# A change to a kernel

A Trainium2 kernel in raw Bass. Each change is traced through the code before it is run; then its result is given, and at the end why.

## The inputs

From the reference program:

~~~python
kernel_name = 'mk_gnn_resnorm_d2_gnn_r32_97d25c'
~~~

The reference program's inputs, by name, type and shape:

~~~text
x: float32 [3125, 256]
src: int32 [50000]
dst: int32 [50000]
edge_weight: float32 [50000]
L0_gnn_W: float32 [512, 256]
L0_gnn_b: float32 [256]
L1_gnn_Wl0: float32 [256, 256]
L1_gnn_Wr0: float32 [256, 256]
L1_gnn_att0: float32 [8, 32]
L1_gnn_b0: float32 [256]
L1_gnn_Wl1: float32 [256, 256]
L1_gnn_Wr1: float32 [256, 256]
L1_gnn_att1: float32 [8, 32]
L1_gnn_b1: float32 [256]
~~~

## The kernel

This version passes the check below. Parts that the changes do not touch are left out, as marked.

~~~python
import concourse.bass as bass
from concourse import mybir
from contextlib import ExitStack
FP32 = mybir.dt.float32
BF16 = mybir.dt.bfloat16
I32 = mybir.dt.int32
ALU = mybir.AluOpType
ACT = mybir.ActivationFunctionType
AX = mybir.AxisListType.X
P = 128
N, D, H, E = 3125, 256, 8, 50000
C = D // H
NT = -(-N // P)
# ... lines 14 to 19 left out
NI = -(-(NB + NT - 1) // CHUNKS) * CHUNKS
RUN = NI // CHUNKS
G = 4
# ... lines 23 to 27 left out
XW = D + H
RW = D + 2 * H
# ... lines 30 to 34 left out
PIECES = 5
# ... lines 36 to 40 left out
    def __init__(self, eng, sem, base=0):
        self.eng, self.sem, self.n = eng, sem, base
# ... lines 43 to 48 left out
def build(nc, x, src, dst, edge_weight, W0, b0, gat, out):
    top = ExitStack()
    def sb(name, shape, dt):
        return top.enter_context(nc.sbuf_tensor(name, shape, dt))
# ... lines 53 to 56 left out
    def piece(k):
        return slice(k * (NT // PIECES), (k + 1) * (NT // PIECES))
    def tiles_at(eng, at, count, most):
        return nc.values_load_multi_w_load_instructions(JROW[0:1, bass.ds(at, count)], (eng.engine,), min_val=0, max_val=most,
                                                        skip_runtime_bounds_check_because="a count of tile boundaries, of which there are most")[1]
    stage_no = [0]
    def stage():
# ... lines 64 to 71 left out
        def sem(name):
            sems.append(nc.alloc_semaphore(name=f"s{k}_{name}"))
            return sems[-1]
        ps = lambda name, shape: ctx.enter_context(nc.psum_tensor(f"p{k}_{name}", shape, FP32))
        return ctx, sem, ps
    with top:
# ... lines 78 to 85 left out
        tab_d = dram("gather_table", [NP, XW], FP32)
        spill_d = dram("gathered", [NG, P, G * RW], FP32)
        sum_d = dram("chunk_summary", [P, 5], FP32)
        carry_d = dram("chunk_carry", [2, P], FP32)
        iota_row = sb("iota_row", [P, P], FP32)
        iota_p = sb("iota_p", [P, 1], FP32)
        ident = sb("ident", [P, P], FP32)
        before = sb("before", [P, P], FP32)
        ones = sb("ones", [P, P], FP32)
        step_no = sb("step_no", [P, G], FP32)
        tile_no = sb("tile_no", [P, NT], FP32)
        X = sb("X", [P, NT * D], FP32)
        Xv = X[:, :].rearrange("p (t d) -> p t d", d=D)
# ... lines 99 to 105 stand in the diff
        WGT = sb("WGT", [P, NI], FP32)
        RESET = sb("RESET", [P, NI], FP32)
        MASK = sb("MASK", [P, NI], FP32)
        START = sb("START", [P, NI], FP32)
        SRCI = sb("SRCI", [P, NI], I32)
        POSI = sb("POSI", [P, NI], I32)
        JROW = sb("JROW", [1, NI + 2 * P], I32)
        FIRST = sb("FIRST", [P, 2, P], FP32)
        arena = sb("arena", [P, 5 * NI * H + 8], FP32)
        SC = arena[:, 0:NI * H]
        SELF = arena[:, NI * H:2 * NI * H]
        EX = arena[:, 2 * NI * H:4 * NI * H]
        RST = arena[:, 4 * NI * H:5 * NI * H + 1]
# ... lines 119 to 125 stand in the diff
        T = work[:, 2 * G * XW:].rearrange("p (s w) -> p s w", s=2)
        GIDX = sb("GIDX", [P, 8, G], I32)
        ctx, sem, ps = stage()
        with ctx:
            M = node[:, 0:NT * EB]
# ... lines 131 to 164 left out
            pad_set, loaded, x_loaded = sem("pad_set"), sem("loaded"), sem("x_loaded")
# ... lines 166 to 171 left out
            with nc.Block() as block:
                @block.sync
                def _(sp):
# ... lines 175 to 181 left out
                    sp.dma_start(Xv[:, 0:NT - 1, :], x[0:(NT - 1) * P, :].rearrange("(t p) d -> p t d", p=P)).then_inc(x_loaded, 16)
                    sp.dma_start(Xv[0:TAIL, NT - 1, :], x[(NT - 1) * P:N, :]).then_inc(x_loaded, 16)
# ... lines 184 to 203 left out
                def _(pool):
# ... lines 205 to 220 left out
                    for row, flat in ((PS, src_d), (PD, dst_d), (PV2, prev_d), (PW, w_d), (PP, pos_d)):
                        for g in range(G):
                            pool.indirect_dma_start(row[:, g, :], None, flat[:, :],
                                                    bass.IndirectOffsetOnAxis(BIX[0:IR, g:g + 1], 0)).then_inc(rows_in, 16)
                @block.vector
                def _(dve):
# ... lines 227 to 244 left out
                    link(dve.tensor_tensor(Mv, BK.unsqueeze(1).broadcast_to([P, NT, EB]),
                                           tile_no[:, :].unsqueeze(2).broadcast_to([P, NT, EB]), ALU.is_equal))
# ... lines 247 to 251 left out
                    link(dve.tensor_tensor(RT, ends, CD[:, 0:NT], ALU.subtract))
# ... lines 253 to 258 left out
                    link(dve.scalar_tensor_tensor(OFF, psum_off[:, 0:NT], -1.0, CD[:, 0:NT], ALU.add, ALU.subtract))
# ... lines 260 to 267 left out
                    link(dve.tensor_tensor(BNDv, BNDv, tile_no[:, 1:NT].unsqueeze(1).broadcast_to([P, 2, NJ]), ALU.add))
# ... lines 269 to 271 left out
                    dve.tensor_tensor(BF, step_no[:, :], JC[:, 0:G], ALU.subtract).then_inc(steps_ready, 1)
# ... lines 273 to 280 left out
                    link(dve.tensor_tensor(VBv, VBv, tile_no[:, 1:NT].unsqueeze(1).broadcast_to([P, 2, NJ]), ALU.add))
# ... lines 282 to 287 left out
                    for g in range(G):
                        ins = dve.tensor_scalar(LC[:, g, :], PD[:, g, :], J128[0:IR, g:g + 1], None, ALU.subtract)
# ... lines 290 to 308 left out
                def _(pe):
                    pe.wait_ge(counts_ready, 1)
                    pe.matmul(psum_off[:, 0:NT], before[:, :], RT, start=True, stop=False)
                    pe.matmul(psum_off[:, 0:NT], ones[:, :], CD[:, 0:NT], start=False, stop=True)
                    pe.matmul(psum_bnd[:, 0:2 * NJ], ones[:, :], CD[:, 1:1 + 2 * NJ], start=True, stop=True).then_inc(sums_ready, 1)
                    pe.wait_ge(rows_ready, 1)
                    for k, row in enumerate((PV2, PS, PP, PW, RS, MK, NS)):
                        if k >= 4:
                            pe.wait_ge(evac, k - 3)
                        for g in range(G):
                            ins = pe.transpose(psum_tr[k % 4][:, g * IR:(g + 1) * IR], row[:, g, :], ident[0:IR, 0:IR])
# ... lines 320 to 329 stand in the diff
                    for r in range(RUN):
                        b = r // 4
                        if b >= 4 and r % 4 == 0:
                            pe.wait_ge(scan_ev, b - 3)
                        ins = pe.transpose(psum_tr[b % 4][:, (r % 4) * P:(r % 4 + 1) * P],
# ... lines 335 to 340 stand in the diff
                    dve.memset(RST[:, NI * H:], 0.0)
# ... lines 342 to 371 stand in the diff
            expd = [ps(f"expd{k}", [P, 2, 512]) for k in range(2)]
            loc_in = [sem(f"loc_in{k}") for k in range(2)]
            hot_ready, exp_ready, u_ready, idx_ready = sem("hot_ready"), sem("exp_ready"), sem("u_ready"), sem("idx_ready")
            scattered = [sem(f"scattered{k}") for k in range(4)]
            turns = NG // 4
            with nc.Block() as block:
# ... lines 378 to 382 left out
                def _(sp):
                    def body(it):
                        for s in range(4):
                            q = 4 * it + s
                            if it is not 0 or s > 1:
                                sp.wait_ge(hot_ready, q - 1)
                            sp.dma_start(LBC[:, s % 2, :], loc_d[bass.ds(G * q, G), :].rearrange("g q -> (g q)").rearrange("(a n) -> a n", a=1)
                                         .broadcast_to([P, G * P])).then_inc(loc_in[s % 2], 16)
                    quads(sp, body)
                @block.vector
                def _(dve):
                    def body(it):
                        for s in range(4):
# ... lines 396 to 399 left out
                            dve.tensor_scalar(OHT[:, s % 2, :], LBC[:, s % 2, :], iota_p[:, 0:1], None, ALU.is_equal).then_inc(hot_ready, 1)
                            if it is not 0:
                                dve.wait_ge(scattered[s], 64 * it)
                            dve.tensor_copy(U[:, s, :, D], SRCI[:, bass.ds(G * q, G)])
                            dve.tensor_copy(GIDX[:, s, :], POSI[:, bass.ds(G * q, G)]).then_inc(idx_ready, 1)
                    quads(dve, body)
                @block.tensor
                def _(pe):
                    def body(it):
                        for s in range(4):
                            q = 4 * it + s
                            pe.wait_ge(hot_ready, q + 1)
# ... lines 412 to 420 stand in the diff
                def _(act):
                    def body(it):
                        for s in range(4):
                            q = 4 * it + s
# ... lines 425 to 428 left out
                            for g in range(G):
                                ins = act.activation(U[:, s, g, 0:D], expd[s % 2][:, g // 2, (g % 2) * D:(g % 2 + 1) * D], ACT.Copy,
                                                     scale=WGT[:, bass.ds(G * q + g, 1)])
# ... lines 432 to 434 left out
                def _(pool):
                    def body(it):
                        for s in range(4):
                            q = 4 * it + s
                            pool.wait_ge(u_ready, q + 1)
                            pool.nop(nofuse=True)
                            for g in range(G):
                                pool.indirect_dma_start(sup_d[:, :], bass.IndirectOffsetOnAxis(GIDX[:, s, g:g + 1], 0), U[:, s, g, :], None,
                                                        bounds_check=EP - 1, oob_is_err=False).then_inc(scattered[s], 16)
                    quads(pool, body)
                    for s in range(4):
                        pool.wait_ge(scattered[s], 64 * turns)
        ctx, sem, ps = stage()
        with ctx:
# ... lines 449 to 456 left out
            with nc.Block() as block:
                def visits(eng, one):
                    for s in range(4):
                        one(s, s, 0, s)
                    with eng.Fori(1, turns) as it:
                        for s in range(4):
                            one(4 * it + s, s, it, 4)
                    for v in range(4 * turns, VS):
                        one(v, v % 4, turns, 4)
                @block.sync
                def _(sp):
                    def one(v, s, turn, past):
                        j = sp.value_load(JROW[0:1, bass.ds(NI + v, 1)], min_val=0, max_val=NJ)
                        m = group_of(v - j, EB // G - 1)
                        if past == 4:
                            sp.wait_ge(sum_ready, v - 3)
                        sp.dma_start(U[:, s], sup_rows[bass.ds(m, 1)].rearrange("a p g w -> (a p) g w")).then_inc(rows_in[s], 16)
                    visits(sp, one)
                @block.gpsimd
                def _(pool):
                    pool.memset(SUP, 0.0).then_inc(cleared, 1)
                @block.vector
                def _(dve):
                    def hots(v, s, turn, past):
# ... lines 481 to 483 left out
                        dve.tensor_tensor(LS[:, s % 2, :], U[:, s, :, D], FIRST[:, 0, bass.ds(v, 1)].broadcast_to([P, G]), ALU.subtract).then_inc(loc_ready, 1)
                        dve.wait_ge(loc_ready, v + 1)
                        dve.tensor_tensor(OH[:, s % 2], iota_row[:, :].unsqueeze(1).broadcast_to([P, G, P]),
                                          LS[:, s % 2, :].unsqueeze(2).broadcast_to([P, G, P]), ALU.is_equal).then_inc(hot_ready, 1)
                    def add(v, s, past):
                        j = dve.value_load(JROW[0:1, bass.ds(NI + v, 1)], min_val=0, max_val=NJ)
# ... lines 490 to 492 left out
                        dve.tensor_tensor(SUP[:, bass.ds(j, 1), :], SUP[:, bass.ds(j, 1), :], sums[s][:, 0:D].unsqueeze(1), ALU.add).then_inc(added, 1)
                    def one(v, s, turn, past):
# ... lines 495 to 499 left out
                    visits(dve, one)
# ... lines 501 to 503 left out
                def _(pe):
                    def one(v, s, turn, past):
                        pe.wait_ge(hot_ready, v + 1)
                        if past == 4:
                            pe.wait_ge(added, v - 3)
                        for g in range(G):
                            ins = pe.matmul(sums[s][:, 0:D], OH[:, s % 2, g, :], U[:, s, g, 0:D], start=(g == 0), stop=(g == G - 1))
                        ins.then_inc(sum_ready, 1)
                    visits(pe, one)
        WB = sb("WB", [P, 4 * D], FP32)
        VEC = sb("VEC", [P, 3, D], FP32)
        STATS = sb("STATS", [P, NT, 8], FP32)
        MOM = sb("MOM", [P, NT, 2], FP32)
        RSTD = sb("RSTD", [P, NT, 2], FP32)
        x1_d = dram("x1", [NP, D], FP32)
        X1 = arena[:, 0:NT * D].rearrange("p (t d) -> p t d", d=D)
        def lagged(eng, one, drain):
            for t in range(4):
                one(t, t, 0)
            with eng.Fori(1, NT // 4 - 1) as it:
                for s in range(4):
                    one(4 * it + s, s, it)
            for t in range((NT // 4 - 1) * 4, NT + drain):
                one(t, t % 4, t // 4)
        def exists(t, k=0):
            return not isinstance(t, int) or 0 <= t + k < NT
# ... lines 530 to 533 left out
        def layernorm(dve, moments, rooted, chain, count, normed, summed=None):
            link = Chain(dve, chain, count)
            for t in range(NT):
                if summed is not None and t % (NT // PIECES) == 0:
                    dve.wait_ge(summed, t // (NT // PIECES) + 1)
                ins = dve.bn_stats(STATS[:, t, 0:6], Xv[:, t, :])
# ... lines 540 to 546 left out
            for t in range(NT):
                ins = dve.tensor_scalar(Xv[:, t, :], Xv[:, t, :], MOM[:, t, 0:1], RSTD[:, t, 1:2], ALU.subtract, ALU.mult)
                if (t + 1) % (NT // PIECES) == 0:
                    ins.then_inc(normed, 1)
        ctx, sem, ps = stage()
        with ctx:
# ... lines 553 to 558 left out
            with nc.Block() as block:
                @block.sync
                def _(sp):
                    sp.dma_start(WB[:, :].rearrange("p (k n) -> p k n", k=4), W0.rearrange("(k p) n -> p k n", p=P)).then_inc(w_in, 16)
                    sp.dma_start(VEC[:, 0, :], b0.rearrange("(a n) -> a n", a=1).broadcast_to([P, D])).then_inc(w_in, 16)
                    for k in range(PIECES):
                        sp.wait_ge(normed, k + 1)
                        sp.dma_start(x1_d[:, :].rearrange("(t p) d -> p t d", p=P)[:, piece(k)], Xv[:, piece(k)]).then_inc(stored, 16)
                    sp.wait_ge(stored, 16 * PIECES)
                @block.gpsimd
                def _(pool):
                    pool.memset(gath[:, 12 * D:], 0.0)
                    def one(t, s, turn):
                        if past(t, 4):
                            pool.wait_ge(transposed, t - 3)
                        pool.tensor_copy(XS[:, s, 0:D].unsqueeze(1), Xv[:, bass.ds(t, 1), :])
                        pool.tensor_copy(XS[:, s, D:2 * D].unsqueeze(1), SUP[:, bass.ds(t, 1), :]).then_inc(copied, 1)
                    lagged(pool, one, 0)
                @block.scalar
                def _(act):
                    def one(t, s, turn):
                        act.wait_ge(transposed, t + 1)
                        if past(t, 2):
                            act.wait_ge(product, t - 1)
                        act.activation(XT[:, s % 2, :], psum_t[s % 2][:, :], ACT.Copy).then_inc(evacuated, 1)
                    lagged(act, one, 0)
                    act.wait_ge(moments, 1)
                    act.activation(RSTD[:, :, 0], MOM[:, :, 1], ACT.Sqrt).then_inc(rooted, 1)
                @block.tensor
                def _(pe):
# ... lines 589 to 595 left out
                    def one(t, s, turn):
                        if exists(t, 1):
# ... lines 598 to 607 left out
                    lagged(pe, one, 0)
                @block.vector
                def _(dve):
                    dve.wait_ge(w_in, 32)
                    def one(q, s, turn):
                        s = s % 2
                        link = Chain(dve, chain, 2 * q)
                        dve.wait_ge(product, q + 1)
                        link(dve.tensor_tensor(O[:, s, :], psum_o[s][:, 0:D], VEC[:, 0, :], ALU.add))
                        dve.wait_ge(transposed, q + 1)
                        link(dve.scalar_tensor_tensor(Xv[:, bass.ds(q, 1), :], O[:, s, :].unsqueeze(1), 0.0, Xv[:, bass.ds(q, 1), :], ALU.max, ALU.add))
                    lagged(dve, one, 0)
                    layernorm(dve, moments, rooted, chain, 2 * NT, normed)
        for layer, (Wl, Wr, att, bias) in enumerate(gat):
            ctx, sem, ps = stage()
            with ctx:
                psum_t = [ps(f"t{k}", [P, 512]) for k in range(2)]
                psum_o = [ps(f"o{k}", [P, 512]) for k in range(2)]
                w_in, copied, transposed, evacuated, product, att_ready, rows_copied = (
                    sem("w_in"), sem("copied"), sem("transposed"), sem("evacuated"), sem("product"), sem("att_ready"), sem("rows_copied"))
# ... lines 628 to 638 stand in the diff
                with nc.Block() as block:
                    @block.sync
                    def _(sp):
                        WBv = WB[:, :].rearrange("p (k n) -> p k n", k=2)
                        sp.dma_start(WBv[:, :, 0:D], Wl.rearrange("(k p) n -> p k n", p=P)).then_inc(w_in, 16)
# ... lines 644 to 646 left out
                        def one(t, s, turn):
                            sp.wait_ge(linear, t + 1)
                            sp.dma_start(tab_d[bass.ds(P * t, P), :], LR[:, s, 0, 0:XW]).then_inc(rows_stored[s], 16)
                        lagged(sp, one, 0)
# ... lines 651 to 653 left out
                    def _(pool):
                        def copy(t, s):
                            if past(t, 4):
                                pool.wait_ge(transposed, t - 3)
                            pool.tensor_copy(XS[:, s, 0:D].unsqueeze(1), Xv[:, bass.ds(t, 1), :]).then_inc(copied, 1)
# ... lines 659 to 677 stand in the diff
                            act.wait_ge(transposed, t + 1)
                            if past(t, 2):
                                act.wait_ge(product, t - 1)
                            act.activation(XT[:, s % 2, 0:D], psum_t[s % 2][:, 0:D], ACT.Copy).then_inc(evacuated, 1)
                        def one(t, s, turn):
                            if exists(t, 1):
                                evacuate(t + 1, (s + 1) % 4)
# ... lines 685 to 704 stand in the diff
                            pe.wait_ge(copied, t + 1)
                            if past(t, 2):
                                pe.wait_ge(evacuated, t - 1)
                            for k in range(2):
                                ins = pe.transpose(psum_t[s % 2][:, k * P:(k + 1) * P], XS[:, s, k * P:(k + 1) * P], ident[:, :])
                            ins.then_inc(transposed, 1)
                        def one(t, s, turn):
                            if exists(t, 1):
# ... lines 713 to 722 left out
                        lagged(pe, one, 0)
                    @block.vector
                    def _(dve):
# ... lines 726 to 730 left out
                        def one(t, s, turn):
                            now, prev = exists(t), past(t, 1)
                            o = (s - 1) % 4
                            if now:
# ... lines 735 to 737 left out
                                dve.tensor_tensor(LIN, LR[:, s, :, 0:D], VEC[:, 1, :].unsqueeze(1).broadcast_to([P, 2, D]),
# ... lines 739 to 741 left out
                                dve.tensor_tensor(ZR[:, s % 2, :], LR[:, s, 0, 0:D], LR[:, s, 1, 0:D], ALU.add).then_inc(z_ready, 1)
                            if prev:
# ... lines 744 to 748 left out
                                dve.tensor_tensor(S8[:, 1, :], LR[:, o, 0, D:D + H], LR[:, o, 1, D:D + H], ALU.add).then_inc(sums_ready, 1)
                            if now:
                                dve.wait_ge(lin_ready, t + 1)
                                dve.tensor_reduce(LR[:, s, :, D:D + H], LIN.rearrange("p k (h c) -> p k h c", c=C), AX, ALU.add).then_inc(linear, 1)
                                dve.wait_ge(z_ready, t + 1)
                                dve.scalar_tensor_tensor(ZR[:, s % 2, :], ZR[:, s % 2, :], 0.0, VEC[:, 2, :], ALU.max, ALU.mult).then_inc(relu_ready, 1)
                            if prev:
                                dve.wait_ge(sums_ready, t)
                                dve.tensor_tensor(LR[:, o, 1, D + H:RW], S8[:, 0, :], S8[:, 1, :], ALU.add).then_inc(self_ready, 1)
                        lagged(dve, one, 1)
            ctx, sem, ps = stage()
            with ctx:
                expd = [ps(f"expd{k}", [P, G, 512]) for k in range(2)]
# ... lines 762 to 768 left out
                GATH2 = EX[:, 0:4 * G * RW].rearrange("p (s g w) -> p s g w", s=4, g=G)
                def ring(s):
                    return GATH[:, s] if s < 4 else GATH2[:, s - 4]
                with nc.Block() as block:
# ... lines 773 to 777 left out
                    def _(pool):
                        def body(it):
                            for s in range(RING):
                                q = RING * it + s
                                pool.wait_ge(idx_ready, q + 1)
                                pool.nop(nofuse=True)
                                for g in range(G):
                                    pool.indirect_dma_start(ring(s)[:, g, 0:XW], None, tab_d[:, :],
                                                            bass.IndirectOffsetOnAxis(GIDX[:, s, g:g + 1], 0)).then_inc(gathered[s], 16)
                        quads(pool, body)
                    @block.sync
                    def _(sp):
                        def spill(q, s, turn):
                            sp.wait_ge(gathered[s], 64 * (turn + 1))
                            sp.dma_start(spill_d[bass.ds(q, 1), :, :].rearrange("a p w -> (a p) w"), ring(s).rearrange("p g w -> p (g w)")).then_inc(spilled[s], 16)
                        def body(it):
                            for s in range(RING):
# ... lines 795 to 797 left out
                                sp.dma_start(LBC[:, s % 4, :], loc_d[bass.ds(G * q, G), :].rearrange("g q -> (g q)")
# ... lines 799 to 808 left out
                    def _(pe):
                        def body(it):
                            for s in range(RING):
                                q = RING * it + s
                                pe.wait_ge(hot_ready, q + 1)
                                if not (it is 0 and s < 2):
# ... lines 815 to 823 stand in the diff
                    def _(dve):
                        Zv = Z.rearrange("p s (g w) -> p s g w", g=G)
                        Tv = T.rearrange("p s (g h c) -> p s g h c", g=G, h=H)
                        def hots(q, s2, s4, turn4, first):
# ... lines 828 to 830 left out
                            dve.tensor_scalar(OHT[:, s2, :], LBC[:, s4, :], iota_p[:, 0:1], None, ALU.is_equal).then_inc(hot_ready, 1)
                        def add(q, s8, turn8, first):
# ... lines 833 to 836 left out
                            dve.tensor_tensor(Zv[:, s8 % 2], expd[s8 % 2][:, :, 0:XW], ring(s8)[:, :, 0:XW], ALU.add).then_inc(z_ready, 1)
                        def score(q, s2):
                            dve.wait_ge(relu_ready, 2 * q + 2)
                            TR = Tv[:, s2, :, :, 0:C]
                            dve.tensor_tensor(TR, TR, VEC[:, 2, :].rearrange("p (h c) -> p h c", h=H).unsqueeze(1).broadcast_to([P, G, H, C]),
                                              ALU.mult).then_inc(weighted, 1)
                            dve.wait_ge(weighted, q + 1)
                            dve.tensor_reduce(SC[:, bass.ds(G * H * q, G * H)], T[:, s2, :].rearrange("p (g c) -> p g c", c=C + 1),
# ... lines 845 to 860 left out
                    def _(act):
                        Zv = Z.rearrange("p s (g w) -> p s g w", g=G)
                        Tv = T.rearrange("p s (g h c) -> p s g h c", g=G, h=H)
                        def body(it, ahead=True):
                            for s in range(RING):
# ... lines 866 to 869 left out
                                act.activation(SELF[:, bass.ds(G * H * q, G * H)].rearrange("p (g h) -> p g h", g=G),
                                               expd[s % 2][:, :, XW:RW], ACT.Copy).then_inc(self_ready, 1)
                                act.activation(Tv[:, s % 2, :, :, 0:C], Zv[:, s % 2, :, 0:D].rearrange("p g (h c) -> p g h c", h=H),
                                               ACT.Relu).then_inc(relu_ready, 1)
                                act.activation(Tv[:, s % 2, :, :, C], Zv[:, s % 2, :, D:XW], ACT.Copy).then_inc(relu_ready, 1)
                                if ahead:
                                    act.wait_ge(gathered[s], 64 * (it + 1))
                                    act.wait_ge(spilled[s], 16 * (it + 1))
                                    act.activation(GIDX[:, s, :], SRCI[:, bass.ds(G * (q + RING), G)], ACT.Copy).then_inc(idx_ready, 1)
                        for s in range(RING):
                            act.activation(GIDX[:, s, :], SRCI[:, G * s:G * (s + 1)], ACT.Copy).then_inc(idx_ready, 1)
# ... lines 881 to 885 left out
            with ctx:
# ... lines 887 to 904 left out
                with nc.Block() as block:
                    @block.vector
                    def _(dve):
                        link = Chain(dve, chain)
                        for r in (slice(0, HALF), slice(HALF, RUN)):
                            FWr = rkh(FW)[:, :, r]
                            link(dve.tensor_tensor(FWr, krh(SC)[:, :, r], krh(SELF)[:, :, r], ALU.max))
                            dve.tensor_tensor(FWr, FWr, krh1(MASK[:, :])[:, :, r].unsqueeze(3).broadcast_to([P, CHUNKS, FWr.shape[2], H]),
# ... lines 913 to 936 left out
                        for k, arr in enumerate((SC, SELF)):
                            dve.wait_ge(barred, k + 1)
                            dve.tensor_tensor(krh(arr), krh(arr), rkh(FW), ALU.subtract).then_inc(shifted, 1)
                    @block.gpsimd
                    def _(pool):
                        pool.memset(ACC, 0.0)
                        pool.wait_ge(masked, 2)
                        for arr, add in ((SC, MASK), (SELF, START)):
                            arr3 = arr.rearrange("p (i h) -> p i h", h=H)
                            pool.tensor_tensor(arr3, arr3, add[:, :].unsqueeze(2).broadcast_to([P, NI, H]), ALU.add).then_inc(barred, 1)
# ... lines 947 to 967 left out
                    def _(act):
                        for dst_buf, full, done in ((D1, to_rows, rows_ev), (FW, to_cols, cols_ev)):
                            for b in range(BANKS):
                                n = min(4, RUN - 4 * b) * P
                                act.wait_ge(full, b + 1)
                                act.activation(dst_buf[:, b * 4 * P:b * 4 * P + n], psum_f[b % 4][:, 0:n], ACT.Copy).then_inc(done, 1)
                        EXv = EX.rearrange("p (i w) -> p i w", w=2 * H)
                        act.wait_ge(shifted, 2)
                        for k, arr in enumerate((SC, SELF)):
                            act.activation(EXv[:, :, k * H:(k + 1) * H], arr.rearrange("p (i h) -> p i h", h=H), ACT.Exp)
# ... lines 978 to 993 left out
            with ctx:
# ... lines 995 to 1003 left out
                EXv = EX.rearrange("p (i w) -> p i w", w=2 * H)
                with nc.Block() as block:
# ... lines 1006 to 1009 left out
                    def visit(eng, v):
                        j = eng.value_load(JROW[0:1, bass.ds(NI + P + v, 1)], min_val=0, max_val=NJ)
                        return j, group_of(v - j, NG - 1)
                    def weigh(eng, s, g0, g1):
                        V = GATH[:, s, g0:g1, 0:D].rearrange("p g (h c) -> p g h c", h=H)
                        return eng.tensor_tensor(V, V, GATH[:, s, g0:g1, D:D + H].unsqueeze(3).broadcast_to([P, g1 - g0, H, C]), ALU.mult)
                    @block.sync
                    def _(sp):
                        def body(it):
                            for s in range(4):
                                v = 4 * it + s
                                j, q = visit(sp, v)
                                if it is not 0:
                                    sp.wait_ge(sum_ready, v - 3)
                                sp.dma_start(GATH[:, s].rearrange("p g w -> p (g w)"), spill_d[bass.ds(q, 1), :, :].rearrange("a p w -> (a p) w")).then_inc(rows_in[s], 16)
                        quads(sp, body)
                    @block.gpsimd
                    def _(pool):
                        def body(it):
                            for s in range(4):
                                pool.wait_ge(appended, 4 * it + s + 1)
                                weigh(pool, s, 0, PG).then_inc(weighted, 1)
                        quads(pool, body)
                    @block.scalar
                    def _(act):
                        def body(it):
                            for s in range(4):
                                v = 4 * it + s
                                j, q = visit(act, v)
                                if it is not 0:
                                    act.wait_ge(loc_ready, v - 3)
                                act.activation(LD[:, s, :], DSTM[:, bass.ds(G * q, G)], ACT.Copy).then_inc(dst_ready, 1)
                                act.wait_ge(rows_in[s], 16 * (it + 1))
                                act.activation(GATH[:, s, :, D:RW], EXv[:, bass.ds(G * q, G), :], ACT.Copy).then_inc(appended, 1)
                        quads(act, body)
                    @block.tensor
                    def _(pe):
                        def body(it):
                            for s in range(4):
# ... lines 1049 to 1054 left out
                                for g in range(G):
                                    ins = pe.matmul(sums[s][:, 0:RW], OH[:, s % 2, g, :], GATH[:, s, g, :], start=(g == 0), stop=(g == G - 1))
# ... lines 1057 to 1059 left out
                    def _(dve):
                        def hots(v, s, it, first):
# ... lines 1062 to 1064 left out
                            dve.tensor_tensor(LS[:, s % 2, :], LD[:, s, :], FIRST[:, 1, bass.ds(v, 1)].broadcast_to([P, G]),
                                              ALU.subtract).then_inc(loc_ready, 1)
# ... lines 1067 to 1069 left out
                            dve.tensor_tensor(OH[:, s % 2], iota_row[:, :].unsqueeze(1).broadcast_to([P, G, P]),
                                              LS[:, s % 2, :].unsqueeze(2).broadcast_to([P, G, P]), ALU.is_equal).then_inc(hot_ready, 1)
                        def add(v, s, first):
                            j = dve.value_load(JROW[0:1, bass.ds(NI + P + v, 1)], min_val=0, max_val=NJ)
# ... lines 1074 to 1076 left out
                            dve.tensor_tensor(ACC[:, bass.ds(j, 1), :], ACC[:, bass.ds(j, 1), :], sums[s][:, 0:RW].unsqueeze(1), ALU.add).then_inc(added, 1)
# ... lines 1078 to 1087 left out
            with ctx:
                XL = EX[:, 0:NT * D].rearrange("p (t d) -> p t d", d=D)
# ... lines 1090 to 1092 left out
                rows_in = [sem(f"rows_in{k}") for k in range(PIECES)]
                chain, own_ready, gelu_in, gelu_ready = sem("chain"), sem("own_ready"), sem("gelu_in"), sem("gelu_ready")
                def by_head(a):
                    return a.unsqueeze(3).broadcast_to([P, NT // PIECES, H, C])
                def split(a):
                    return a.rearrange("p t (h c) -> p t h c", h=H)
                with nc.Block() as block:
                    @block.sync
                    def _(sp):
                        for k in range(PIECES):
                            sp.dma_start(XL[:, piece(k)], tab_d[:, 0:D].rearrange("(t p) d -> p t d", p=P)[:, piece(k)]).then_inc(rows_in[k], 16)
                        if layer == len(gat) - 1:
                            sp.dma_start(X1, x1_d[:, :].rearrange("(t p) d -> p t d", p=P)).then_inc(x1_in, 16)
                            sp.wait_ge(x1_in, 16)
                    @block.gpsimd
                    def _(pool):
                        pool.wait_ge(chain, 2)
                        for k in range(PIECES):
                            pool.wait_ge(rows_in[k], 16)
                            pool.tensor_tensor(split(XL[:, piece(k)]), split(XL[:, piece(k)]), by_head(SW[:, piece(k)]), ALU.mult).then_inc(own_ready, 1)
                        for k in range(PIECES):
                            pool.wait_ge(gelu_ready, k + 1)
                            pool.tensor_tensor(Xv[:, piece(k)], Xv[:, piece(k)], XL[:, piece(k)], ALU.add)
                    @block.vector
                    def _(dve):
# ... lines 1118 to 1123 left out
                        for k in range(PIECES):
# ... lines 1125 to 1128 left out
                            dve.tensor_tensor(Y, Y, VEC[:, 0, :].unsqueeze(1).broadcast_to([P, NT // PIECES, D]), ALU.add).then_inc(gelu_in, 1)
                    @block.scalar
                    def _(act):
                        for k in range(PIECES):
                            act.wait_ge(gelu_in, k + 1)
                            act.activation(XL[:, piece(k)], XL[:, piece(k)], ACT.Gelu).then_inc(gelu_ready, 1)
        ctx, sem, ps = stage()
        with ctx:
            summed, chain, moments, rooted, normed, stored = (sem("summed"), sem("chain"), sem("moments"), sem("rooted"), sem("normed"), sem("stored"))
            with nc.Block() as block:
                @block.sync
                def _(sp):
                    for k in range(PIECES):
                        sp.wait_ge(normed, k + 1)
                        t0, t1 = k * (NT // PIECES), min((k + 1) * (NT // PIECES), NT - 1)
                        sp.dma_start(out[t0 * P:t1 * P, :].rearrange("(t p) d -> p t d", p=P), Xv[:, t0:t1, :]).then_inc(stored, 16)
                    sp.dma_start(out[(NT - 1) * P:N, :], Xv[0:TAIL, NT - 1, :]).then_inc(stored, 16)
                    sp.wait_ge(stored, 16 * (PIECES + 1))
                @block.vector
                def _(dve):
                    layernorm(dve, moments, rooted, chain, 0, normed, summed)
                @block.gpsimd
                def _(pool):
                    for k in range(PIECES):
                        pool.tensor_tensor(Xv[:, piece(k)], Xv[:, piece(k)], X1[:, piece(k)], ALU.add).then_inc(summed, 1)
                @block.scalar
                def _(act):
                    act.wait_ge(moments, 1)
                    act.activation(RSTD[:, :, 0], MOM[:, :, 1], ACT.Sqrt).then_inc(rooted, 1)
# ... lines 1158 to 1164 left out
    arrays, ins = {}, []
# ... lines 1166 to 1174 left out
~~~

## The check

Each version is built for the chip and then run in the instruction-level simulator with its race detector on. The run must end, and the outputs must be finite and agree with the reference within bounds. A version can fail by a data race, a semaphore race, a deadlock, NaN or inf, wrong values, a read of memory that it has not written, or a refusal by the build. The simulator fills memory that was never written with NaN and refuses most reads of bytes that still belong to an earlier tile.

## Change 1, to the kernel above

~~~diff
--- before.py
+++ after.py
@@ -99,7 +99,7 @@
         gath = sb("gath", [P, 4 * G * RW], FP32)
         GATH = gath[:, :].rearrange("p (s g w) -> p s g w", s=4, g=G)
         node = sb("node", [P, 3 * NT * RW // 2], FP32)
-        PARTS = node[:, :].bitcast(BF16).rearrange("p (k t w) -> p k t w", k=3, t=NT)
+        TARGET = node[:, 0:NT * RW].rearrange("p (t w) -> p t w", t=NT)
         ACC = node[:, 0:NT * RW].rearrange("p (t w) -> p t w", t=NT)
         SUP = node[:, 0:NT * D].rearrange("p (t d) -> p t d", t=NT)
         DSTM = sb("DSTM", [P, NI], FP32)
@@ -119,7 +119,7 @@
         D1 = EX[:, 0:NI * H]
         FW = EX[:, NI * H:2 * NI * H]
         LBC = sb("LBC", [P, 4, G * P], BF16)
-        OHT = sb("OHT", [P, 2, G * P], BF16)
+        OHT = sb("OHT", [P, 2, G * P], FP32)
         OH = sb("OH", [P, 2, G, P], FP32)
         work = sb("work", [P, 4 * G * XW], FP32)
         Z = work[:, 0:2 * G * XW].rearrange("p (s w) -> p s w", s=2)
@@ -320,10 +320,8 @@
                         ins.then_inc(trans, 1)
             with nc.Block() as block:
                 scan_tr, scan_ev, ch2 = sem("scan_tr"), sem("scan_ev"), sem("ch2")
-                res, high, rest, middle, rest2 = sem("res"), sem("high"), sem("rest"), sem("middle"), sem("rest2")
+                res = sem("res")
                 RX = arena[:, 0:NI * H].rearrange("p (r k h) -> p r k h", r=RUN, k=CHUNKS)
-                R1 = EX[:, 0:NT * D]
-                R1v = R1.rearrange("p (t d) -> p t d", d=D)
                 @block.tensor
                 def _(pe):
                     pe.wait_ge(res, 1)
@@ -335,6 +333,7 @@
                                            arena[:, r * P:(r + 1) * P], ident[:, :])
                         if r % 4 == 3 or r == RUN - 1:
                             ins.then_inc(scan_tr, 1)
+                    pe.wait_ge(x_loaded, 32)
                 @block.vector
                 def _(dve):
                     link = Chain(dve, ch2)
@@ -342,30 +341,10 @@
                     link(dve.tensor_copy(T[:, 0, 0:2 * P], TI))
                     link(dve.tensor_scalar(FIRST[:, :, :].rearrange("p k v -> p (k v)"), T[:, 0, 0:2 * P], float(P), None, ALU.mult))
                     dve.tensor_copy(RX, RESET[:, :].rearrange("p (k r) -> p r k", k=CHUNKS).unsqueeze(3).broadcast_to([P, RUN, CHUNKS, H])).then_inc(res, 1)
-                    for k in range(PIECES):
-                        dve.wait_ge(high, k + 1)
-                        dve.tensor_tensor(R1v[:, piece(k)], Xv[:, piece(k)], PARTS[:, 0, piece(k), 0:D], ALU.subtract).then_inc(rest, 1)
                     for b in range(-(-RUN // 4)):
                         n = min(4, RUN - 4 * b) * P
                         dve.wait_ge(scan_tr, b + 1)
                         dve.tensor_copy(RST[:, b * 4 * P:b * 4 * P + n], psum_tr[b % 4][:, 0:n]).then_inc(scan_ev, 1)
-                @block.gpsimd
-                def _(pool):
-                    for k in range(PIECES):
-                        pool.wait_ge(middle, k + 1)
-                        pool.tensor_tensor(R1v[:, piece(k)], R1v[:, piece(k)], PARTS[:, 1, piece(k), 0:D], ALU.subtract).then_inc(rest2, 1)
-                @block.scalar
-                def _(act):
-                    act.wait_ge(x_loaded, 32)
-                    for k in range(PIECES + 2):
-                        if k < PIECES:
-                            act.activation(PARTS[:, 0, piece(k), 0:D], Xv[:, piece(k)], ACT.Copy).then_inc(high, 1)
-                        if 1 <= k <= PIECES:
-                            act.wait_ge(rest, k)
-                            act.activation(PARTS[:, 1, piece(k - 1), 0:D], R1v[:, piece(k - 1)], ACT.Copy).then_inc(middle, 1)
-                        if k >= 2:
-                            act.wait_ge(rest2, k - 1)
-                            act.activation(PARTS[:, 2, piece(k - 2), 0:D], R1v[:, piece(k - 2)], ACT.Copy)
         ctx, sem, ps = stage()
         with ctx:
             U = gath[:, 0:4 * G * UW].rearrange("p (s g w) -> p s g w", s=4, g=G)
@@ -412,9 +391,8 @@
                             if it is not 0 or s > 1:
                                 pe.wait_ge(u_ready, q - 1)
                             for g, j in enumerate(tiles_at(pe, G * q, G, NT - 1)):
-                                for k in range(3):
-                                    ins = pe.matmul(expd[s % 2][:, g // 2, (g % 2) * D:(g % 2 + 1) * D], OHT[:, s % 2, g * P:(g + 1) * P],
-                                                    PARTS[:, k, bass.ds(j, 1), 0:D], start=(k == 0), stop=(k == 2))
+                                ins = pe.matmul(expd[s % 2][:, g // 2, (g % 2) * D:(g % 2 + 1) * D], OHT[:, s % 2, g * P:(g + 1) * P],
+                                                Xv[:, bass.ds(j, 1), :], start=True, stop=True)
                             ins.then_inc(exp_ready, 1)
                     quads(pe, body)
                 @block.scalar
@@ -628,11 +606,9 @@
                 lin_ready, z_ready, sums_ready, linear, relu_ready, self_ready = (
                     sem("lin_ready"), sem("z_ready"), sem("sums_ready"), sem("linear"), sem("relu_ready"), sem("self_ready"))
                 rows_stored = [sem(f"rows_stored{k}") for k in range(4)]
-                high, rest, middle, rest2 = sem("high"), sem("rest"), sem("middle"), sem("rest2")
                 def part(at, n):
                     return arena[:, at:at + n]
                 LR = part(0, 8 * RW).rearrange("p (s k w) -> p s k w", s=4, k=2)
-                RES = part(8 * RW, 4 * RW).rearrange("p (s w) -> p s w", s=4)
                 LIN = part(12 * RW, 2 * D).rearrange("p (k w) -> p k w", k=2)
                 ZR = part(12 * RW + 2 * D, 2 * D).rearrange("p (s w) -> p s w", s=2)
                 S8 = part(12 * RW + 4 * D, 2 * H).rearrange("p (k w) -> p k w", k=2)
@@ -659,19 +635,9 @@
                         def one(t, s, turn):
                             if exists(t, 3):
                                 copy(t + 3, (s + 3) % 4)
-                            if exists(t, -3):
-                                s3 = (s - 3) % 4
-                                pool.wait_ge(middle, t - 2)
-                                pool.tensor_tensor(RES[:, s3, :].unsqueeze(1), RES[:, s3, :].unsqueeze(1), PARTS[:, 1, bass.ds(t - 3, 1), :],
-                                                   ALU.subtract).then_inc(rest2, 1)
-                            if exists(t, -2):
-                                s2 = (s - 2) % 4
-                                pool.wait_ge(high, t - 1)
-                                pool.tensor_tensor(RES[:, s2, :].unsqueeze(1), LR[:, s2, 1, :].unsqueeze(1), PARTS[:, 0, bass.ds(t - 2, 1), :],
-                                                   ALU.subtract).then_inc(rest, 1)
                         for t in range(3):
                             copy(t, t)
-                        lagged(pool, one, 3)
+                        lagged(pool, one, 0)
                     @block.scalar
                     def _(act):
                         def evacuate(t, s):
@@ -685,20 +651,13 @@
                             if exists(t):
                                 act.wait_ge(product, t + 1)
                                 if past(t, 4):
-                                    act.wait_ge(rest, t - 3)
                                     act.wait_ge(rows_stored[s], 16 * turn)
                                 act.activation(LR[:, s, :, 0:D], psum_o[s % 2][:, :].rearrange("p (k d) -> p k d", k=2), ACT.Copy).then_inc(rows_copied, 1)
-                            if exists(t, -4):
-                                act.wait_ge(rest2, t - 3)
-                                act.activation(PARTS[:, 2, bass.ds(t - 4, 1), :], RES[:, s, :].unsqueeze(1), ACT.Copy)
-                            if exists(t, -3):
-                                act.wait_ge(rest, t - 2)
-                                act.activation(PARTS[:, 1, bass.ds(t - 3, 1), :], RES[:, (s - 3) % 4, :].unsqueeze(1), ACT.Copy).then_inc(middle, 1)
                             if exists(t, -2):
                                 act.wait_ge(self_ready, t - 1)
-                                act.activation(PARTS[:, 0, bass.ds(t - 2, 1), :], LR[:, (s - 2) % 4, 1, :].unsqueeze(1), ACT.Copy).then_inc(high, 1)
+                                act.activation(TARGET[:, bass.ds(t - 2, 1), :], LR[:, (s - 2) % 4, 1, :].unsqueeze(1), ACT.Copy)
                         evacuate(0, 0)
-                        lagged(act, one, 4)
+                        lagged(act, one, 2)
                     @block.tensor
                     def _(pe):
                         def transpose(t, s):
@@ -815,9 +774,8 @@
                                     pe.wait_ge(z_ready, q - 1)
                                     pe.wait_ge(self_ready, q - 1)
                                 for g, j in enumerate(tiles_at(pe, G * q, G, NT - 1)):
-                                    for k in range(3):
-                                        ins = pe.matmul(expd[s % 2][:, g, 0:RW], OHT[:, s % 2, g * P:(g + 1) * P],
-                                                        PARTS[:, k, bass.ds(j, 1), :], start=(k == 0), stop=(k == 2))
+                                    ins = pe.matmul(expd[s % 2][:, g, 0:RW], OHT[:, s % 2, g * P:(g + 1) * P],
+                                                    TARGET[:, bass.ds(j, 1), :], start=True, stop=True)
                                 ins.then_inc(exp_ready, 1)
                         quads(pe, body)
                     @block.vector
~~~

### Trace

1. The hunks in order.
- Views: `PARTS` (bf16, three planes on `node`) goes and `TARGET` (fp32, `node[:, 0:NT*RW]`) comes.
- `OHT` becomes FP32.
- First stage, second Block: four semaphores, `R1`/`R1v` on `EX`, the DVE subtract loop, the whole pool block and the whole scalar block go. PE gains `pe.wait_ge(x_loaded, 32)`.
- Edge stage: three bf16 matmuls become one fp32 matmul on `Xv`.
- Layer linear stage: `high`, `rest`, `middle`, `rest2` and `RES` go. Pool keeps only the copies with drain 0. ACT writes `TARGET` with drain 2.
- Layer gather stage: one fp32 matmul on `TARGET` into `expd[s % 2][:, g, 0:RW]`.

2. Space. `OHT` goes from 2·512·2 = 2048 to 4096 bytes. `arena[:, r*P:(r+1)*P]` holds (k h) with H = 8, so CHUNKS = 16. If NB = 391, NI = 416. Bytes per partition: X 25600, gath 17408, node 40800, arena 66592, work 16896, seven NI rows 11648, JROW 2688, FIRST 1024, LBC, OHT and OH 12288, four P×P tables 2048, small tables about 250, WB 4096, VEC 3072, STATS, MOM and RSTD 1200. The sum is about 205610. The Trainium skill's SBUF page gives about 208 KiB usable, 212992 bytes. About 7.3 KB remains, so this closes on the printed allocations.

3. Operands. `dve.tensor_scalar(OHT[...], LBC[...], iota_p[:, 0:1], None, ALU.is_equal)` reads bf16 and writes fp32 in SBUF, which VectorE can do. Both matmul operands are then fp32. The kernel already multiplies fp32 `OH` by fp32 `U`. Output widths are D = 256 (two per 512-column bank) and RW = 272 (one per bank). Each stays inside 2 KiB.

4. PSUM flags in the edge stage. g = 0 and g = 1 share a bank and both use `start=True`. Does the second start spoil the first? The start clears bits, not data, and no later matmul accumulates on columns 0:256. Closed.

5. Who orders X before its new reader? The two loads add 16 each to `x_loaded`. The removed ACT wait at 32 is replaced by PE's wait at 32 before the Block ends. PE itself is the next reader, in the edge stage. Rows 53 to 127 of tile 24 are not loaded by the printed DMAs. The removed ACT copy read all of `Xv[:, piece(4)]`, so their initialisation belongs to left-out lines that the diff does not touch. `Xv` is not written until the residual stage. The order closes.

6. Deadlock from the removed blocks. In the first stage, `high`, `rest`, `middle` and `rest2` lose both producers and waiters. The scan loop still waits on `scan_tr`, which PE increments after `res`. No printed wait on a removed name remains.

7. Layer ACT loop. t = 0: wait product 1, write LR slot 0. t = 2: wait self_ready 1, copy LR slot 0 to TARGET tile 0. t = 4: wait product 5 and rows_stored[0] at 16, overwrite slot 0. Is the read at t = 2 finished? ACT evaluates in order, and `evacuate(4)` at t = 3 comes after that read. PE's product 5 needs that evacuation. DVE's reads of tile 0 ended by self_ready 1, already awaited. Middle trip t = 10: it copies tile 8 from slot 0, while tile 12 enters slot 0 at t = 12. Last trips: `lagged(act, one, 2)` ends at t = 26, waits self_ready 25 and writes TARGET tile 24. DVE runs with drain 1 to t = 25, where it gives the 25th `self_ready`. No cycle, and all 25 tiles are written.

8. Pool loop. Copies 0, 1, 2 go first, then t = 0 copies 3, and t = 21 copies 24. Later trips fail `exists(t, 3)`. With drain 0 nothing is lost.

9. `node` sharing. `SUP` was last read in the first linear stage. TARGET is then written at 0:6800, and `ACC` is cleared on the same bytes after the gather stage. Each use is in its own stage. Closed.

10. What else did the removed `R1` do? It wrote `EX[:, 0:NT*D]`, floats 0 to 6399 of EX, on all 128 partitions. A later view is `GATH2 = EX[:, 0:4 * G * RW]`, floats 0 to 4351, all inside that range. The gather writes only `ring(s)[:, g, 0:XW]`, 264 of 272 columns. The spill reads everything: `ring(s).rearrange("p g w -> p (g w)")` into `spill_d`. For s = 4, g = 0, EX floats 264 to 271 are read and no gather writes them.

11. Is there another writer of those floats before layer 0's spill? EX starts at arena float 2·416·8 = 6656. `RX` ends at 3328. `LR`, `LIN`, `ZR` and `S8` end at 12·272 + 1024 + 16 = 4304. `RST` starts at 13312. `D1`, `FW`, `EXv` and `XL` are written only in later stages, and `X1` only at the end. The edge stage uses gath for `U`. No printed line other than the removed ones initialises them. Views at lines 131 to 164 might lie on arena and are not printed, and neither are lines 762 to 768 and 773 to 777.

12. Does such a read matter? After the reload, ACT overwrites `GATH[:, s, :, D:RW]` before the multiply, so the junk columns never reach the output. For slots 0 to 3, however, the first linear stage has `pool.memset(gath[:, 12 * D:], 0.0)`. `ring(s)` for s < 4 needs columns XW:RW initialised only for this spill, as `Zv` reads 0:XW. That memset has no other visible use, while EX has no matching memset. The pattern fits `R1` having covered EX. In layer 1 the floats hold layer 0's data, so the first layer is the one exposed.

13. Weighing. The orderings, drains, operand types and space close. The remaining fault is the spill of slots 4 to 7 in layer 0, reading EX columns that no printed line writes any more. It is met on every schedule unless left-out first-stage views fill those bytes on all partitions. The forecast is a read of never-written memory, with a real share left to the unseen lines.

Verdict before the run: it reads memory that it has not written, or goes out of bounds (chance of passing: 33 in 100).

### Result

The version read memory that it had not written, or went out of bounds.

~~~text
RuntimeError: Attempt to read data for sbuf tensor arena (id: 25) accessed memory that's partially uninitialized
~~~

## Trying a fix

Steps 10 to 12 found it. The message's `arena` (id 25) holds `EX`, and so `GATH2`. The likely reader is layer 0's `spill_d` write of slots 4 to 7, columns 264 to 271. Floats 0 to 4351 of `EX` need a writer beforehand, replacing `R1`.

~~~diff
--- before.py
+++ after.py
@@ -636,4 +636,5 @@
                             if exists(t, 3):
                                 copy(t + 3, (s + 3) % 4)
+                        pool.memset(EX[:, 0:4 * G * RW], 0.0)
                         for t in range(3):
                             copy(t, t)
~~~

The fill covers all of `GATH2` on 128 partitions, one stage before the gathers, as `gath`'s memset does for the other slots. Arena views printed in this stage end at float 4304, below `EX` at 6656. No space or semaphore count changes. Stage ends must order it against the gather DMAs. The remaining risk is an earlier reader in left-out lines, or a second fault so far hidden. Chance of passing: 84 in 100.

The patched version passed the check.

The run confirms that filling `EX` floats 0 to 4351 clears the refusal; it was not run on a chip. It cures the unwritten read without altering the output or giving up part of the change. "Floats 0 to 4351 of `EX` need a writer" is too wide: the gathers fill all but 128. "as `gath`'s memset does for the other slots" is false: that starts at float 3072. Layer 1's fill is unneeded.

## Why change 1 failed

The check's rule decides the case: a DMA's read of unwritten SBUF bytes is refused, even where the bytes are dead. Before the change, the subtract into `R1` filled them as a side effect. After the reload ACT overwrites columns 256 to 271 before the matmul, and the `add` after the gather uses only `0:XW`, so no wrong value arises. On a chip (not run) only dead bytes would be carried to `spill_d` and back.

The trace in hindsight. The forecast before the first run was right. Steps 10 and 11 decided it, and the pass of the patched version bears them out.

Step 12 is loose where it says "For slots 0 to 3, however, the first linear stage has" the `gath` memset. That memset starts at float 12·256 = 3072, while each slot takes 4·272 = 1088 floats. It misses slots 0 and 1 and most of slot 2, whose bytes must come from other writers of `gath`, such as `U` (its width `UW` is not printed) or perhaps `XS` (its view is not printed). The finding on `EX` is unaffected.

Steps 2 and 11, and the 6656 of the fix, rested on a guessed NI = 416, and the fix also rested on stage ends in left-out lines to order its fill before the gathers. Further, step 5 on left-out lines for rows 53 to 127 of tile 24, step 11 on unseen views. The failing result and the later pass together settle step 11's doubt: no hidden line filled all those `arena` bytes.

To carry over. When a change deletes a temporary that shares a buffer with later views, check whether its writes were the only initialisation of bytes that a later instruction reads, such as columns that a whole-row DMA reads but the gather before it does not fill.
